# A change to a kernel

A Trainium2 kernel in raw Bass. Each change is traced through the code before it is run; then its result is given, and at the end why.

## The inputs

The reference program's inputs, by name, type and shape:

~~~text
x: float32 [4, 256, 512]
ctx_4096: float32 [4, 64, 512]
g_xattn: float32 [2]
g_ffn: float32 [2]
L0_xattn_Wq: float32 [512, 4096]
L0_xattn_bq: float32 [4096]
L0_xattn_Wkv: float32 [512, 2048]
L0_xattn_bkv: float32 [2048]
L0_xattn_Wo: float32 [4096, 512]
L0_xattn_bo: float32 [512]
L0_ffn_w_gate_up: float32 [2752, 512]
L0_ffn_w_down: float32 [512, 1376]
L1_xattn_Wq: float32 [512, 4096]
L1_xattn_Wk: float32 [512, 1024]
L1_xattn_Wv: float32 [512, 1024]
L1_xattn_Wo: float32 [4096, 512]
L1_xattn_q_norm_w: float32 [128]
L1_xattn_k_norm_w: float32 [128]
L1_ffn_base_W: float32 [512, 512]
L1_ffn_gate_W: float32 [28, 512]
L1_ffn_lora_A: float32 [28, 8, 512]
L1_ffn_lora_B: float32 [28, 512, 8]
~~~

## The kernel

This version passes the check below. Parts that the changes do not touch are left out, as marked.

~~~python
import math
import concourse.bass as bass
from concourse import mybir
from contextlib import ExitStack
F32 = mybir.dt.float32
F32R = mybir.dt.float32r
ALU = mybir.AluOpType
ACT = mybir.ActivationFunctionType
AX = mybir.AxisListType
PART = 128
BATCH, SEQ, HID = 4, 256, 512
CTX = 64
CH = HID // PART
NT = BATCH * SEQ // PART
HD = 128
NKV = 8
# ... lines 17 to 37 left out
class LayerNorm:
    def __init__(self, k, sem):
        self.k = k
        self.stats, self.mv, self.ms, self.rstd, self.xn, self.turned, self.hi_done, self.split = (
            sem("ln_" + n) for n in ("stats", "mv", "ms", "rstd", "xn", "turned", "hi", "split"))
    def dve_stats(self, dve, c, t):
        k, m = self.k, NT * c + t
        dve.bn_stats(k.ln_st[:, t, :], k.x[:, t, :]).then_inc(self.stats, 1)
        dve.wait_ge(self.stats, m + 1)
        dve.bn_aggr(k.ln_mv[:, t, :], k.ln_st[:, t, :]).then_inc(self.mv, 1)
    def pool_rstd(self, pool, c, t):
        k, m = self.k, NT * c + t
        pool.wait_ge(self.mv, m + 1)
        pool.tensor_scalar(k.ln_rs[:, t:t + 1], k.ln_mv[:, t, 1:2], LN_EPS, float(HD) if c == 0 else 1.0, ALU.add, ALU.mult)
        pool.tensor_scalar(k.ln_nb[:, t:t + 1], k.ln_mv[:, t, 0:1], -1.0, None, ALU.mult).then_inc(self.ms, 1)
        pool.wait_ge(self.ms, 2 * m + 1)
        pool.tensor_tensor(k.ln_rs[:, t:t + 1], k.ln_rs[:, t:t + 1], k.minus_half[:, 0:1], ALU.pow).then_inc(self.ms, 1)
        pool.wait_ge(self.ms, 2 * m + 2)
        pool.tensor_tensor(k.ln_nb[:, t:t + 1], k.ln_nb[:, t:t + 1], k.ln_rs[:, t:t + 1], ALU.mult).then_inc(self.rstd, 1)
    def act_norm(self, act, c, t):
        k, m = self.k, NT * c + t
        act.wait_ge(self.rstd, m + 1)
        if m >= 2:
            act.wait_ge(self.turned, m - 1)
        n = HID - 1 if c == 0 else HID
        act.activation(k.xn_tok[:, t % 2, 0:n], k.x[:, t, 0:n], ACT.Identity, bias=k.ln_nb[:, t:t + 1],
                       scale=k.ln_rs[:, t:t + 1]).then_inc(self.xn, 1)
    def pe_turn(self, pe, c, t, bank):
        k, m = self.k, NT * c + t
        pe.wait_ge(self.xn, m + 1)
        if m >= 2:
            pe.wait_ge(self.split, m - 1)
        for i in range(CH):
            last = pe.transpose(bank[:, i * PART:(i + 1) * PART], k.xn_tok[:, t % 2, i * PART:(i + 1) * PART], k.ident[:, :])
        last.then_inc(self.turned, 1)
    def act_hi(self, act, c, t, bank):
        k, m = self.k, NT * c + t
        act.wait_ge(self.turned, m + 1)
        act.activation(k.xnT[0][:, :, t * PART:(t + 1) * PART], bank.rearrange("p (c q) -> p c q", c=CH),
                       ACT.Copy).then_inc(self.hi_done, 1)
    def dve_lo(self, dve, c, t, bank):
        k, m = self.k, NT * c + t
        dve.wait_ge(self.hi_done, m + 1)
        dve.tensor_tensor(k.xnT[1][:, :, t * PART:(t + 1) * PART], bank.rearrange("p (c q) -> p c q", c=CH),
                          f(k.xnT[0][:, :, t * PART:(t + 1) * PART]), ALU.subtract).then_inc(self.split, 1)
def attn0_phase(nc, k, sem, ln):
    in_ctx, in_x, in_small, in_bo = sem("in_ctx"), [sem(f"in_x{t}") for t in range(4)], sem("in_small"), sem("in_bo")
    ident0, ident, gates, gbo_done, ctx_hi, ctx_lo, xn_one, bo_added = (
        sem(n) for n in ("ident0", "ident", "gates", "gbo", "ctx_hi", "ctx_lo", "xn_one", "bo_added"))
    kv_in, q_in, o_in, kv_hi, q_hi, o_hi, kv_lo, q_lo, o_lo, bias_in = (
        sem("a0_" + n) for n in ("kv_in", "q_in", "o_in", "kv_hi", "q_hi", "o_hi", "kv_lo", "q_lo", "o_lo", "bias_in"))
    q_row_set, q_shifted = sem("a0_q_row_set"), sem("a0_q_shifted")
    prep_full, prep_hi, prep_free, s_full, nb_ready, p_exp, p_rec, p_ready, pt_full, pt_hi, pt_lo, o_full, x_done = (
        sem("a0_" + n) for n in ("prep_full", "prep_hi", "prep_free", "s_full", "nb", "p_exp", "p_rec",
                                 "p_ready", "pt_full", "pt_hi", "pt_lo", "o_full", "x_done"))
    OWN_PREP = {0: [("vw", 1, 0)], 1: [("vw", 2, 0)], 2: [("vw", 3, 0)], 3: [("vw", 0, 1)],
                4: [("vw", 1, 1)], 5: [("vw", 2, 1)], 6: [("vw", 3, 1)]}
    NEXT_PREP = {3: [("kv", 0)], 7: [("kv", 1)], 8: [("wk", 0), ("wk", 1), ("wk", 2)], 9: [("wk", 3), ("wk", 4), ("wk", 5)],
                 10: [("wk", 6), ("wk", 7), ("vw", 0, 0)]}
    ORDER = sum((OWN_PREP.get(s, []) + NEXT_PREP.get(s, []) for s in range(NT + 3)), [])
    LAST_ORDER = sum(OWN_PREP.values(), [])
# ... lines 99 to 104 stand in the diff
    LAST = slice(HID - 1, HID)
    wq4, wo4 = [by_head(w[:, :]) for w in k.w_q0], [by_head(w[:, :]) for w in k.w_o0]
    wkv4 = [w[:, :].rearrange("p (c n) -> p c n", c=CH) for w in k.w_kv]
    ctx4 = [w[:, :].rearrange("p (c n) -> p c n", c=CH) for w in k.ctxT]
    raw_q4 = by_head(k.raw_q[:, :])
    s_bank, pt_bank, o_bank = [k.bank[3], k.bank[4]], k.bank[5], [k.bank[6], k.bank[7]]
# ... lines 111 to 113 left out
    arrived, hi_of, lo_of = {"kv": kv_in, "q": q_in, "o": o_in}, {"kv": kv_hi, "q": q_hi, "o": o_hi}, {"kv": kv_lo, "q": q_lo, "o": o_lo}
    def place(base, fill, nxt=True):
        if base is None:
            at = slot = HEAD_ORDER.index(fill)
        else:
# ... lines 119 to 126 stand in the diff
        return bank.rearrange("p (h b k) -> p h b k", h=2, b=BATCH)
    def head_bank(t):
        return (s_bank + o_bank)[t % 4]
    def ln_bank(t):
# ... lines 131 to 133 left out
    def piece(kind, i):
        n = width[kind] // CONV[kind]
# ... lines 136 to 140 left out
    def sync(sp):
        def weights(kind):
            sp.dma_start(raw[kind][:, :], k.d["w0" + kind][0:PART, :]).then_inc(arrived[kind], 16)
        sp.dma_start(k.xn_tok[:, :, :].rearrange("p a b -> p (a b)"), k.d["ctxT"]).then_inc(in_ctx, 16)
        weights("kv")
        weights("q")
# ... lines 147 to 155 stand in the diff
                sp.wait_ge(lo_of[kind], g * CONV[kind])
                sp.dma_start(raw[kind][:, :], k.d["w0" + kind][bass.ts(g, PART), :]).then_inc(arrived[kind], 16)
        sp.wait_ge(kv_lo, NKV * CONV["kv"])
        k.ffn0_gate_up(sp, 0)
        sp.wait_ge(prep_full, HEAD + FILLS * (NKV - 2) + ORDER.index(("wk", 7)) + 1)
        k.ffn0_gate_up(sp, 1)
        sp.wait_ge(q_lo, NKV * CONV["q"])
        k.ffn0_down(sp, 0)
        sp.wait_ge(o_lo, NKV * CONV["o"])
        k.ffn0_down(sp, 1)
    def gpsimd(pool):
        def hi_piece(kind, i):
            s = piece(kind, i)
            return pool.tensor_copy(wts[kind][0][:, s], raw[kind][:, s]).then_inc(hi_of[kind], 1)
        def lo_piece(kind, g, i):
            s = piece(kind, i)
            pool.wait_ge(hi_of[kind], CONV[kind] * g + i + 1)
            pool.tensor_tensor(wts[kind][1][:, s], raw[kind][:, s], f(wts[kind][0][:, s]), ALU.subtract).then_inc(lo_of[kind], 1)
        def next_ready(g, t):
            if t == 0:
                pool.wait_ge(q_in, 16 * g + 16)
            elif 3 <= t < 6:
                pool.wait_ge(q_shifted, CONV["q"] * g + t - 2)
            elif t == 6:
                pool.wait_ge(q_shifted, CONV["q"] * g + GH)
                pool.wait_ge(o_in, 16 * g + 16)
                pool.wait_ge(prep_full, HEAD + FILLS * (g - 1) + ORDER.index(("vw", 0, 1)) + 1)
            elif t == 7:
                pool.wait_ge(prep_full, HEAD + FILLS * (g - 1) + ORDER.index(("vw", 3, 1)) + 1)
        def next_split(g, t):
            if t == 0:
                q_last_row(pool).then_inc(q_row_set, 1)
            elif 3 <= t < 7:
                hi_piece("q", t - 3)
                if t == 6:
                    hi_piece("o", 0)
                lo_piece("q", g, t - 3)
                if t == 6:
                    lo_piece("o", g, 0)
            elif t == 7:
                for h in range(1, GH):
                    hi_piece("o", h)
                for h in range(1, GH):
                    lo_piece("o", g, h)
        def split_kv(g, used):
            pool.wait_ge(kv_in, 16 * g + 16)
            pool.wait_ge(prep_free, used)
            pool.tensor_tensor(k.bias[:, :], k.raw_kv[:, KVW:KVW + GH + 2], k.zeros[:, :], ALU.add).then_inc(bias_in, 1)
            for i in range(CONV["kv"]):
# ... lines 205 to 215 stand in the diff
                p = by_head(k.p0[:, t % 4, :])
# ... lines 217 to 228 stand in the diff
        pool.wait_ge(ident0, 1)
        pool.affine_select(out=k.ident[:, :], in_=k.ident[:, :], compare_op=ALU.not_equal, fill=1.0,
# ... lines 231 to 247 stand in the diff
        body(NKV - 1, False)
    def vector(dve):
        def head_kv_lo(i):
            p = piece("kv", i)
            dve.wait_ge(kv_hi, i + 1)
            dve.tensor_tensor(k.w_kv[1][:, p], k.raw_kv[:, p], f(k.w_kv[0][:, p]), ALU.subtract).then_inc(kv_lo, 1)
        def head_q_row():
# ... lines 255 to 257 left out
            dve.wait_ge(bias_in, 1)
            dve.tensor_copy(raw_q4[:, :, LAST], k.bias[:, 0:GH].unsqueeze(2))
        def head_q_shift(h):
            dve.tensor_scalar(raw_q4[:, h, 0:HID - 1], raw_q4[:, h, 0:HID - 1], k.q_last[:, h:h + 1], None,
                              ALU.add).then_inc(q_shifted, 1)
# ... lines 263 to 266 left out
        def prep(base, fill, nxt=True):
            (at, bank), kind = place(base, fill, nxt), fill[0]
            dve.wait_ge(prep_hi, at + 1)
            if kind == "kv":
                j = fill[1]
                last = dve.scalar_tensor_tensor(
                    out=k.kvT[1][:, j, :], in0=bank[:, 0:BATCH * CTX], scalar=k.bias[:, GH + j:GH + j + 1],
                    in1=f(k.kvT[0][:, j, :]), op0=ALU.add, op1=ALU.subtract)
            elif kind == "wk":
                c, hp = divmod(fill[1], 2)
                last = dve.tensor_tensor(wk_view(k.WK[1], c, hp), wk_bank(bank), f(wk_view(k.WK[0], c, hp)), ALU.subtract)
            else:
                _, h, pr = fill
                r = slice(64 * (h % 2), 64 * (h % 2) + 64)
                for bp in range(2):
                    last = dve.tensor_tensor(k.VW[1][r, h // 2, 2 * pr + bp, :], bank[64 * bp:64 * bp + 64, :],
                                             f(k.VW[0][r, h // 2, 2 * pr + bp, :]), ALU.subtract)
            last.then_inc(prep_free, 1)
        def row_sums(g, t):
            dve.wait_ge(p_exp, NT * g + t + 1)
# ... lines 287 to 298 stand in the diff
                    x_add(g, s - 4)
                    if not nxt and s - 4 <= LN_TILES:
                        dve.wait_ge(x_done, n - 3)
# ... lines 302 to 314 stand in the diff
                    dve.tensor_tensor(k.pT0[1][:, t % 2, :], pt_bank[:, 0:256], f(k.pT0[0][:, t % 2, :]),
                                      ALU.subtract).then_inc(pt_lo, 1)
                if not nxt and s == 1:
                    k.ffn0_w_hi(dve, 0)
                if not nxt and s >= 7:
                    ln.dve_lo(dve, 1, s - 7, ln_bank(s - 7))
            x_add(g, NT - 1)
        def stats(t):
            dve.wait_ge(in_x[t // 2], 16)
            ln.dve_stats(dve, 0, t)
# ... lines 325 to 330 left out
        bias_copy(dve).then_inc(bias_in, 1)
        for i in range(CONV["kv"]):
# ... lines 333 to 339 left out
        prep(None, ("kv", 0))
        stats(0)
        head_q_lo(2)
        head_q_lo(3)
        stats(1)
        prep(None, ("kv", 1))
        dve.wait_ge(in_small, 32)
        dve.scalar_tensor_tensor(out=k.qkw[:, :], in0=k.normw[:, 0:1], scalar=float(HD) ** 0.5, in1=k.normw[:, 1:2],
# ... lines 348 to 359 stand in the diff
            body(g, True)
        body(NKV - 1, False)
        ln.dve_lo(dve, 1, LN_TILES, ln_bank(LN_TILES))
    def scalar(act):
        def prep(base, fill, nxt=True):
            (at, bank), kind = place(base, fill, nxt), fill[0]
            act.wait_ge(prep_full, at + 1)
            if kind == "kv":
                j = fill[1]
                last = act.activation(k.kvT[0][:, j, :], bank[:, 0:BATCH * CTX], ACT.Identity,
                                      bias=k.bias[:, GH + j:GH + j + 1])
            elif kind == "wk":
                c, hp = divmod(fill[1], 2)
                last = act.activation(wk_view(k.WK[0], c, hp), wk_bank(bank), ACT.Copy)
            else:
                _, h, pr = fill
                r = slice(64 * (h % 2), 64 * (h % 2) + 64)
                for bp in range(2):
                    last = act.activation(k.VW[0][r, h // 2, 2 * pr + bp, :], bank[64 * bp:64 * bp + 64, :], ACT.Copy)
            last.then_inc(prep_hi, 1)
# ... lines 380 to 396 stand in the diff
                if s < NT:
                    act.wait_ge(nb_ready, n + 1)
                    for h in range(GH):
                        last = act.activation(k.p0[:, s % 4, h * CTX:(h + 1) * CTX],
# ... lines 401 to 406 stand in the diff
                    ln.act_norm(act, 1, s - 5)
                if not nxt and s >= 6:
                    ln.act_hi(act, 1, s - 6, ln_bank(s - 6))
        def head_hi(kind, i):
# ... lines 411 to 416 left out
        for i in range(CONV["kv"]):
            head_hi("kv", i)
        for h in range(GH):
            head_q_hi(h)
            if h == 1:
                act.wait_ge(bias_in, 1)
                prep(None, ("kv", 0))
# ... lines 424 to 443 stand in the diff
    def tensor(pe):
        def prep(base, fill, g, nxt=True):
            (at, bank), kind = place(base, fill, nxt), fill[0]
            if not (isinstance(at, int) and at < 3):
                pe.wait_ge(prep_free, at - 2)
            if kind == "kv":
                j = fill[1]
                if j == 0 and base is not None:
                    pe.wait_ge(kv_lo, CONV["kv"] * (g + 1))
                for c in range(CH):
                    if j == 0 and base is None and c % 2 == 0:
                        pe.wait_ge(kv_lo, c // 2 + 1)
                    last = mm3(pe, bank[:, 0:BATCH * CTX], [w[:, c, j * HD:(j + 1) * HD] for w in wkv4],
                               [w[:, c, :] for w in ctx4], c == 0, c == CH - 1)
            elif kind == "wk":
                c, hp = divmod(fill[1], 2)
                if fill[1] == 0:
                    pe.wait_ge(prep_free, place(base, ("kv", 0))[0] + 1)
                    if base is not None:
                        pe.wait_ge(q_lo, CONV["q"] * (g + 1))
                if base is None and c == 0:
                    pe.wait_ge(q_lo, 2 * hp + 2)
                for h in range(2):
                    last = mm3(pe, bank[:, h * 256:(h + 1) * 256],
                               [w[:, 2 * hp + h, c * PART:(c + 1) * PART] for w in wq4],
                               [w[:, 0, :] for w in k.kvT], True, True)
            else:
                _, h, pr = fill
                if (h, pr) == (0, 0):
                    pe.wait_ge(prep_free, place(base, ("kv", 1))[0] + 1)
                if pr == 0:
                    pe.wait_ge(o_lo, CONV["o"] * g + h + 1)
                last = mm3(pe, bank, [w[:, 1, pr * PART:(pr + 1) * PART] for w in k.kvT],
                           [w[:, h, :] for w in wo4], True, True)
            last.then_inc(prep_full, 1)
        def body(g, first, nxt):
# ... lines 480 to 499 stand in the diff
                    if not (first and t == 0):
                        pe.wait_ge(pt_lo, n - 2)
                    for hp in range(2):
                        last = pe.transpose(pt_bank[:, hp * PART:(hp + 1) * PART],
                                            k.p0[:, t % 4, hp * PART:(hp + 1) * PART], k.ident[:, :])
                    last.then_inc(pt_full, 1)
                if s >= 3:
                    t = s - 3
                    pe.wait_ge(pt_lo, n - 2)
                    if t == 0:
# ... lines 510 to 516 stand in the diff
                                   [w[:, hp, t // 2, :] for w in k.VW], hp == 0, hp == 1)
                    last.then_inc(o_full, 1)
                if not nxt and s in (6, 7):
                    pe.wait_ge(prep_free, base + OWN + s - 8)
                if not nxt and s >= 6:
                    ln.pe_turn(pe, 1, s - 6, ln_bank(s - 6))
        pe.wait_ge(ctx_lo, 1)
        prep(None, ("kv", 0), 0)
# ... lines 525 to 536 stand in the diff
        body(NKV - 1, False, False)
    return sync, gpsimd, vector, scalar, tensor
def ffn0_buffers(k, scope, sb, pair):
    k.raw_gu1 = sb(scope, "raw_gu1", [CH * 2 * PART])
    k.w_gu = [k.w_kv, pair(scope, "w_gu1", [CH * 2 * PART])]
# ... lines 542 to 580 left out
def ffn0_phase(nc, k, sem, ln):
# ... lines 582 to 584 left out
    h_hi, h_lo, o_full, x_done = sem("f0_h_hi"), sem("f0_h_lo"), sem("f0_o_full"), k.f0_x_done
    STEPS = [(half, i) for half in range(2) for i in range(IC)]
    raws = [k.raw_kv, k.raw_gu1]
    gate_bank, up_bank, o_bank = [k.bank[2], k.bank[0]], [k.bank[3], k.bank[1]], k.bank[4:8]
# ... lines 589 to 596 left out
    def ln_tiles(n):
        if 0 <= n < 3:
            return 1, 5 + n, o_bank[n]
        if IC + 1 <= n < IC + 5:
            return 2, n - IC - 1, o_bank[n - IC - 1]
# ... lines 602 to 612 left out
    def gpsimd(pool):
        for n, (half, i) in enumerate(STEPS):
# ... lines 615 to 619 left out
            if ln_tiles(n):
                ln.pool_rstd(pool, *ln_tiles(n)[:2])
        for t in (4, 5):
            ln.pool_rstd(pool, 2, t)
    def vector(dve):
# ... lines 625 to 630 left out
        for n, (half, i) in enumerate(STEPS):
# ... lines 632 to 636 left out
            dve.scalar_tensor_tensor(out=k.f_a[p, s, :], in0=k.f_tanh[p, s, :], scalar=1.0, in1=gate_bank[s][p, :],
                                     op0=ALU.add, op1=ALU.mult).then_inc(a_done, 1)
# ... lines 639 to 645 left out
            for m in DOWN.get(n, []):
                dn(m)
            if ln_tiles(n - 2):
                ln.dve_lo(dve, *ln_tiles(n - 2))
            if n == len(STEPS) - 1:
                k.attn1_split_q(dve)
            if i == IC - 1:
                for j in range(4):
                    dve.wait_ge(o_full, 4 * half + j + 1)
                    t = 4 * half + j
                    dve.scalar_tensor_tensor(out=k.x[:, t, :], in0=o_bank[j][:, :], scalar=k.gate[:, 2:3],
                                             in1=k.x[:, t, :], op0=ALU.mult, op1=ALU.add).then_inc(x_done, 1)
                    dve.wait_ge(x_done, t + 1)
# ... lines 659 to 662 left out
                    if half == 1 and j >= 2:
                        ln.dve_lo(dve, 2, t - 2, ln_bank(j - 2))
    def scalar(act):
# ... lines 666 to 674 left out
        for n, (half, i) in enumerate(STEPS):
            p = slice(0, width(i))
            act.wait_ge(gu_full, n + 1)
            act.activation(k.f_tanh[p, n % 2, :], gate_bank[n % 2][p, :], ACT.Tanh, scale=0.5).then_inc(tanh_done, 1)
            for m in DOWN.get(n, []):
                dn(m)
            hi(n)
            if ln_tiles(n - 1):
                ln.act_norm(act, *ln_tiles(n - 1)[:2])
            if ln_tiles(n - 2):
                ln.act_hi(act, *ln_tiles(n - 2))
        for j in range(2):
            ln.act_norm(act, 2, 4 + j)
        for j in range(2):
            ln.act_hi(act, 2, 4 + j, ln_bank(j))
    def tensor(pe):
        for n, (half, i) in enumerate(STEPS):
            w, s = width(i), n % 2
            pe.wait_ge(gu_wlo, n + 1)
            if n < 2:
                pe.wait_ge(ln.split, NT + 4 + n)
# ... lines 696 to 703 left out
            if ln_tiles(n - 2):
                ln.pe_turn(pe, *ln_tiles(n - 2))
            if i == IC - 1:
                if half == 0:
                    pe.wait_ge(dn_lo, IC)
                for j in range(4):
                    if j < 3 or half == 1:
                        pe.wait_ge(ln.split, 2 * NT + j + 1 if half == 1 else NT + 5 + j + 1)
                    for m in range(IC):
# ... lines 713 to 715 left out
                        last = mm3(pe, o_bank[j][:, :], [v[p, m, j * PART:(j + 1) * PART] for v in k.hT],
                                   [v[p, m, :] for v in k.w_dn], m == 0, m == IC - 1)
                    last.then_inc(o_full, 1)
                    if half == 1 and j in (1, 2):
                        pe.wait_ge(h_done, len(STEPS))
                        ln.pe_turn(pe, 2, 3 + j, ln_bank(j - 1))
    return sync, gpsimd, vector, scalar, tensor
def attn1_loads(k, sem):
# ... lines 724 to 727 left out
    def split_kv(dve):
        dve.wait_ge(k.a1_in["kv"], 16)
        dve.tensor_copy(k.w_kv[0][:, :], raw["kv"]).then_inc(k.a1_kv_whi, 2)
        dve.wait_ge(k.a1_kv_whi, 2)
        dve.tensor_tensor(k.w_kv[1][:, :], raw["kv"], f(k.w_kv[0][:, :]), ALU.subtract).then_inc(k.a1_kv_wlo, 2)
# ... lines 733 to 740 left out
    k.attn1_load, k.attn1_split_kv, k.attn1_split_q = load, split_kv, split_q
# ... lines 742 to 752 left out
def attn1_phase(nc, k, sem, ln):
# ... lines 754 to 767 left out
    CONV = {"kv": 2, "q": 4, "o": 4}
    KEYS, UNITS = SEQ + CTX, NKV * BATCH
# ... lines 770 to 781 left out
    def y_bank(b, kind, j=0, alone=False):
# ... lines 783 to 786 left out
        return by[((0, 8, 15, 23)[b] + order.index(name)) % 2]
    def x_bank(b, kind, j=0, alone=False):
# ... lines 789 to 792 left out
        return bx[(9 * b + order.index(name)) % 2]
    def ln_tiles(n):
        if not isinstance(n, int):
            return []
        return {1: [(2, 6), (2, 7)], UNITS - 2: [(3, 0), (3, 1)], UNITS - 1: [(3, 2), (3, 3)]}.get(n, [])
# ... lines 798 to 809 left out
    def piece(kind, i):
        n = cols[kind] // CONV[kind]
        return slice(i * n, (i + 1) * n)
    def weights(kind, g, i):
        s = piece(kind, i)
        if kind == "kv" and isinstance(g, int) and g == NKV:
            c = slice(2 * i, 2 * i + 2)
            return k.raw_ag[:, c, :], k.w_ag[0][:, c, 0:LR + NEXP], k.w_ag[1][:, c, 0:LR + NEXP]
        return raw[kind][:, s], flat[kind][0][:, s], flat[kind][1][:, s]
    def pieces(g, b):
        return {1: [("o", g, i) for i in range(CONV["o"])],
                3: [("kv", g + 1, i) for i in range(CONV["kv"])] + [("q", g + 1, i) for i in range(CONV["q"])]}.get(b, [])
    def loop(eng, body, tail):
        body(0, True, True)
        with eng.Fori(1, NKV - 1) as g:
            body(g, False, True)
        body(NKV - 1, False, False)
        tail(NKV * BATCH)
    ffn1 = Ffn1(k, sem, ln, free={"kv": kv_wlo, "q": q_wlo, "exp": exp_done, "scores": s_full, "w_kv": kv_full,
                                  "turned": t_split, "x": x_added, "whi": kv_whi}, conv=CONV, units=UNITS)
    def sync(sp):
        with sp.Fori(1, NKV) as g:
            for kind, src in (("o", "w1o"), ("kv", "w1kv"), ("q", "w1q")):
                sp.wait_ge(wlo[kind], g * CONV[kind])
                sp.dma_start(raw[kind][:, 0:cols[kind]], k.d[src][bass.ts(g, PART), :]).then_inc(arrived[kind], 16)
        for kind in ("kv", "q", "o"):
            sp.wait_ge(wlo[kind], NKV * CONV[kind])
            k.ffn1_load(sp, kind)
        ffn1.sp_stores(sp)
    def gpsimd(pool):
# ... lines 840 to 845 left out
        def body(g, first, nxt):
            for b in range(BATCH):
                n = BATCH * g + b
                pool.wait_ge(ssk_ready, n + 1)
                pool.tensor_tensor(k.rk[:, :], k.ssk[:, :], k.rms_eps[:, 0:3], ALU.add).then_inc(rk_ms, 1)
                pool.wait_ge(rk_ms, n + 1)
                pool.tensor_tensor(k.rk[:, :], k.rk[:, :], k.minus_half[:, 0:3], ALU.pow).then_inc(rk_ready, 1)
                for tile in ln_tiles(n):
                    ln.pool_rstd(pool, *tile)
                pool.wait_ge(ssq_ready, n + 1)
                pool.tensor_tensor(k.rq[:, :], k.ssq[:, :], k.rms_eps[:, :], ALU.add).then_inc(rq_ms, 1)
                pool.wait_ge(rq_ms, n + 1)
                pool.tensor_tensor(k.rq[:, :], k.rq[:, :], k.minus_half[:, 0:8], ALU.pow).then_inc(rq_ready, 1)
                p_scale(n, 1)
                p_scale(n, 2)
        pool.memset(k.rms_eps[:, :], HD * RMS_EPS)
        pool.memset(k.ssk[:, :], 1.0).then_inc(stats_set, 1)
        def tail(n):
            ffn1.pool_weights(pool)
            for t in range(4, NT):
                ln.pool_rstd(pool, 3, t)
        loop(pool, body, tail)
    def vector(dve):
        def w_lo(kind, g, i):
            src, hi, lo = weights(kind, g, i)
            dve.wait_ge(whi[kind], CONV[kind] * g + i + 1)
# ... lines 872 to 888 left out
        def x_add(u, b, j):
            t = 2 * ((b - 1) % BATCH) + j
            dve.wait_ge(d_full, 2 * u + j + 1)
            dve.scalar_tensor_tensor(out=k.x[:, t, :], in0=y_bank(b, "d", j)[:, :], scalar=k.gate[:, 1:2],
                                     in1=k.x[:, t, :], op0=ALU.mult, op1=ALU.add).then_inc(x_added, 1)
        def q_squares(n, tile):
            dve.wait_ge(q_copied, 2 * n + tile + 1)
            for i in range(4):
                q = k.q_raw[:, tile, i * HD:(i + 1) * HD]
                last = dve.tensor_tensor_reduce(k.dump[:, 4 * tile + i, :], q, q, 1.0, 0.0, ALU.mult, ALU.add,
# ... lines 899 to 929 left out
        def k_squares(g, b):
            if b % 2 == 0:
                dve.wait_ge(kc_copied, 2 * g + b // 2 + 1)
            for i in range(3 if b % 2 == 0 else 2):
                last = dve.tensor_tensor_reduce(k.dump[:, 2 * GH + i, :], k.k_raw[:, i, :], k.k_raw[:, i, :], 1.0, 0.0,
                                                ALU.mult, ALU.add, k.ssk[:, i:i + 1])
# ... lines 936 to 944 left out
        def body(g, first, nxt):
            for b in range(BATCH):
                n, prev = BATCH * g + b, not (first and b == 0)
                u, conv = n - 1, pieces(g, b)
                if prev:
                    for tile in ln_tiles(u)[1:]:
                        ln.dve_lo(dve, *tile, ln_bank(b - 1, 1))
# ... lines 952 to 955 left out
                if b % 2 == 1 and not (first and b == 1):
                    v_lo(g, b)
                if not (first and b == 1):
# ... lines 959 to 971 left out
                if not nxt and b >= 2:
# ... lines 973 to 1021 left out
                for tile in ln_tiles(n)[:1]:
                    ln.dve_lo(dve, *tile, ln_bank(b, 0))
                scale_p(n, 3)
        def tail(n):
# ... lines 1026 to 1028 left out
            ln.dve_lo(dve, *ln_tiles(u)[1], ln_bank(BATCH - 1, 1))
# ... lines 1030 to 1048 left out
            ln.dve_lo(dve, 3, 4, ffn1.ln_bank(4))
# ... lines 1050 to 1052 left out
            ln.dve_lo(dve, 3, 5, ffn1.ln_bank(5))
            ffn1.dve_out(dve, 1)
            for s in range(3, NT):
                if s in (4, 5):
                    ln.dve_lo(dve, 3, s + 2, ffn1.ln_bank(s + 2))
# ... lines 1058 to 1066 left out
        for g in range(NKV):
            body(g, g == 0, g < NKV - 1)
        tail(NKV * BATCH)
    def scalar(act):
# ... lines 1071 to 1097 left out
        def w_hi(kind, g, i):
            src, hi, _ = weights(kind, g, i)
# ... lines 1100 to 1115 left out
        def body(g, first, nxt):
            for b in range(BATCH):
                n, prev = BATCH * g + b, not (first and b == 0)
                u, conv = n - 1, pieces(g, b)
                if prev:
                    for tile in ln_tiles(u)[1:]:
                        ln.act_hi(act, *tile, ln_bank(b - 1, 1))
                    t_evac(u, b, 2)
                if not (first and b == 1):
# ... lines 1125 to 1129 left out
                if b == 1 and not first:
# ... lines 1131 to 1146 left out
                for late in ln_tiles(n):
                    ln.act_norm(act, *late)
# ... lines 1149 to 1164 left out
                for tile in ln_tiles(n)[:1]:
                    ln.act_hi(act, *tile, ln_bank(b, 0))
                exps(n, 3)
        def tail(n):
            u = n - 1
            ffn1.act_ag(act, 0)
            ln.act_hi(act, *ln_tiles(u)[1], ln_bank(BATCH - 1, 1))
# ... lines 1172 to 1179 left out
            ln.act_norm(act, 3, 4)
            pv_evac(u, 0, 1)
            ffn1.act_ag(act, 2)
            ln.act_norm(act, 3, 5)
# ... lines 1184 to 1186 left out
            ln.act_hi(act, 3, 4, ffn1.ln_bank(4))
            ln.act_norm(act, 3, 6)
            ln.act_hi(act, 3, 5, ffn1.ln_bank(5))
            for s in range(3, NT):
                if s in (4, 5):
                    ln.act_hi(act, 3, s + 2, ffn1.ln_bank(s + 2))
# ... lines 1193 to 1195 left out
                if s == 3:
                    ln.act_norm(act, 3, 7)
            ffn1.act_hgT(act, NT - 1)
        loop(act, body, tail)
    def tensor(pe):
        def turn(u, b, j, late=False):
# ... lines 1202 to 1208 left out
            if late:
                c, t = late
                pe.wait_ge(ln.split, NT * c + t + 1)
            elif j >= 2:
# ... lines 1213 to 1252 left out
        def scores(n, b, j):
# ... lines 1254 to 1256 left out
            if not (isinstance(n, int) and 4 * n + j < 2):
# ... lines 1258 to 1265 left out
                last = mm3(pe, y_bank(b, "kv")[:, tile * 256:tile * 256 + 256],
                           [w[:, c, t * PART:(t + 1) * PART] for w in k.xnT],
                           [w[:, c, :] for w in w_kv3], c == 0, c == CH - 1)
            if tile == 1:
                last.then_inc(kv_full, 1)
        def kv_proj(g, b, prev, deep):
            u = BATCH * g + b - 1
            if b == 0:
                pe.wait_ge(kv_wlo, CONV["kv"] * (g + 1))
# ... lines 1275 to 1282 left out
            if prev and late:
                pe.wait_ge(t_split, 6 * u + 2)
                ln.pe_turn(pe, *late[1], ln_bank(b - 1, 1))
# ... lines 1286 to 1288 left out
        def body(g, first, nxt):
            for b in range(BATCH):
                n, prev = BATCH * g + b, not (first and b == 0)
                u, deep = n - 1, not (first and b < 2)
                late = ln_tiles(n)
                if not (first and b == 1):
# ... lines 1295 to 1313 left out
                if b == 0:
                    pe.wait_ge(q_wlo, CONV["q"] * (g + 1))
# ... lines 1316 to 1341 left out
                if not prev:
                    pe.wait_ge(ln.split, 2 * NT + 6)
# ... lines 1344 to 1347 left out
                if prev:
                    if b == 1:
                        pe.wait_ge(o_wlo, CONV["o"] * (g + 1))
# ... lines 1351 to 1361 left out
                for tile in late[:1]:
                    pe.wait_ge(t_split, 6 * n + 1)
                    ln.pe_turn(pe, *tile, ln_bank(b, 0))
        def tail(n):
# ... lines 1366 to 1369 left out
            ln.pe_turn(pe, *late[1], ln_bank(BATCH - 1, 1))
# ... lines 1371 to 1387 left out
            ln.pe_turn(pe, 3, 4, ffn1.ln_bank(4))
            out(u, 0, 1)
            pe.wait_ge(x_added, 2 * n - 1)
            ln.pe_turn(pe, 3, 5, ffn1.ln_bank(5))
            ffn1.pe_low_rank(pe, 1)
            for s in range(3, NT):
                if s == 4:
                    pe.wait_ge(x_added, 2 * n)
                if s in (4, 5):
                    ln.pe_turn(pe, 3, s + 2, ffn1.ln_bank(s + 2))
# ... lines 1398 to 1405 left out
        loop(pe, body, tail)
    return sync, gpsimd, vector, scalar, tensor
def ffn1_loads(k, sem):
    k.f1_in = {"kv": k.a1_in["kv"], "q": k.a1_in["q"], "o": sem("f1_in_o")}
    def load(sp, kind):
# ... lines 1411 to 1413 left out
        elif kind == "q":
# ... lines 1415 to 1439 left out
class Ffn1:
    def __init__(self, k, sem, ln, free, conv, units):
        self.k, self.ln, self.free, self.conv, self.units = k, ln, free, conv, units
        (self.b_hi, self.b_lo, self.pad, self.ag_full, self.ag_out, self.o_full, self.t_full, self.t_hi, self.t_lo,
         self.x_done, self.stored, self.route, self.t_gap, self.exp_done, self.hg_done, self.iota_set) = (
            sem("f1_" + n) for n in ("b_hi", "b_lo", "pad", "ag_full", "ag_out", "o_full", "t_full", "t_hi", "t_lo",
                                     "x_done", "stored", "route", "gap", "exp", "hg_done", "iota"))
        self.o_bank = [k.bank[0], k.bank[2], k.bank[3]]
# ... lines 1448 to 1451 left out
    def sp_stores(self, sp):
        k = self.k
        for t in range(NT):
            sp.wait_ge(self.x_done, t + 1)
            sp.dma_start(k.out[t * PART:(t + 1) * PART, :], k.x[:, t, :]).then_inc(self.stored, 16)
        sp.wait_ge(self.stored, 16 * NT)
    def pool_weights(self, pool):
# ... lines 1459 to 1464 left out
        pool.iota(k.iota_i, pattern=[[1, NEXP]], base=0, channel_multiplier=0).then_inc(self.iota_set, 1)
# ... lines 1466 to 1508 left out
    def dve_out(self, dve, t):
        k = self.k
        dve.wait_ge(self.o_full, t + 1)
        dve.scalar_tensor_tensor(out=k.x[:, t, :], in0=self.o_bank[t % 3], scalar=k.gate[:, 3:4], in1=k.x[:, t, :],
                                 op0=ALU.mult, op1=ALU.add).then_inc(self.x_done, 1)
# ... lines 1514 to 1528 left out
    def pe_ag(self, pe, s):
        k = self.k
        tok = slice(s * PART, (s + 1) * PART)
        if s == 0:
            pe.wait_ge(self.pad, 1)
            pe.wait_ge(self.free["kv"], self.conv["kv"] * (NKV + 1))
# ... lines 1535 to 1537 left out
        pe.wait_ge(self.ln.split, 3 * NT + s + 1)
# ... lines 1539 to 1542 left out
    def pe_base(self, pe, s):
        k = self.k
        tok = slice(s * PART, (s + 1) * PART)
        if s == 0:
            pe.wait_ge(self.free["q"], self.conv["q"] * (NKV + 1))
        if s == 1:
            pe.wait_ge(self.free["exp"], 4 * self.units)
        if s >= 3:
            pe.wait_ge(self.x_done, s - 2)
# ... lines 1552 to 1585 left out
        k.gate_raw, k.gate = sb(stack, "gate_raw", [4]), sb(stack, "gate", [4])
# ... lines 1587 to 1596 left out
        ln = LayerNorm(k, sem)
# ... lines 1598 to 1609 left out
            k.bias, k.q_last, k.zeros = sb(scope, "bias", [GH + 2]), sb(scope, "q_last", [GH]), sb(scope, "zeros", [GH + 2])
# ... lines 1611 to 1697 left out
~~~

## The check

Each version is built for the chip and then run in the instruction-level simulator with its race detector on. The run must end, and the outputs must be finite and agree with the reference within bounds. A version can fail by a data race, a semaphore race, a deadlock, NaN or inf, wrong values, a read of memory that it has not written, or a refusal by the build. The simulator fills memory that was never written with NaN and refuses most reads of bytes that still belong to an earlier tile.

## Change 1, to the kernel above

~~~diff
--- before.py
+++ after.py
@@ -99,6 +99,7 @@
     FILLS, OWN = len(ORDER), len(LAST_ORDER)
     HEAD = FILLS - OWN
     LN_TILES = 4
+    EARLY = 4
     HEAD_WK = [("wk", 2 * c + hp) for hp in range(2) for c in range(CH)]
     HEAD_ORDER = [("kv", 0), ("kv", 1)] + HEAD_WK + [("vw", 0, 0)]
     CONV = {"kv": 2, "q": 4, "o": 4}
@@ -119,8 +120,17 @@
             i = (ORDER if nxt else LAST_ORDER).index(fill)
             at, slot = base + i, HEAD + i
         return at, k.bank[slot % 3]
-    def steps_fills(s, nxt):
-        return OWN_PREP.get(s, []) + (NEXT_PREP.get(s, []) if nxt else [])
+    def steps_fills(s, nxt, first=False):
+        own, more = OWN_PREP.get(s, []), NEXT_PREP.get(s, []) if nxt else []
+        if first and s == 3:
+            return own
+        if first and s == 4:
+            return NEXT_PREP[3] + own + more
+        return own + more
+    def late_tile(s, first):
+        return first and EARLY + s < NT
+    def late_bank(s):
+        return o_bank[s % 2]
     def wk_view(w, c, hp):
         return w[:, c, :, 2 * hp:2 * hp + 2, :].rearrange("p b h k -> p h b k")
     def wk_bank(bank):
@@ -147,9 +157,10 @@
         sp.dma_start(k.gate_raw[:, :], k.d["gates"].to_broadcast([PART, 4])).then_inc(in_small, 16)
         sp.dma_start(k.normw[:, :], k.d["normw"]).then_inc(in_small, 16)
         for i in range(4):
+            if i == 2:
+                weights("o")
             sp.dma_start(k.x[:, 2 * i:2 * i + 2, :],
                          k.d["x"][i * 256:(i + 1) * 256, :].rearrange("(t p) c -> p t c", p=PART)).then_inc(in_x[i], 16)
-        weights("o")
         sp.dma_start(k.bo[:, :], k.d["bo"].to_broadcast([PART, HID])).then_inc(in_bo, 16)
         with sp.Fori(1, NKV) as g:
             for kind in ("kv", "q", "o"):
@@ -205,11 +216,22 @@
                 hi_piece("kv", i)
             for i in range(CONV["kv"]):
                 lo_piece("kv", g, i)
+        BIAS = {0: [0, 1, 2], 1: [3, 4], 2: [5, 6], 3: [7]}
+        def split_o(i):
+            hi_piece("o", i)
+            lo_piece("o", 0, i)
         def body(g, nxt):
-            if nxt:
-                first = isinstance(g, int) and g == 0
-                split_kv(g + 1, 2 if first else HEAD + FILLS * (g - 1) + ORDER.index(("kv", 1)) + 1)
+            first = isinstance(g, int) and g == 0
+            if nxt and not first:
+                split_kv(g + 1, HEAD + FILLS * (g - 1) + ORDER.index(("kv", 1)) + 1)
+            if not nxt:
+                pool.wait_ge(gbo_done, 1)
             for t in range(NT):
+                if first and t < 2:
+                    split_o(t + 2)
+                    ln.pool_rstd(pool, 0, EARLY + 1 + t)
+                if first and t == 3:
+                    split_kv(1, 2)
                 if nxt:
                     next_ready(g + 1, t)
                 pool.wait_ge(p_rec, NT * g + t + 1)
@@ -217,12 +239,15 @@
                 pool.tensor_tensor(p, p, spread(k.rinv0[:, t % 4, :]), ALU.mult).then_inc(p_ready, 1)
                 if nxt:
                     next_split(g + 1, t)
-                elif t == 2:
+                if first and t == 1:
+                    ln.pool_rstd(pool, 0, NT - 1)
+                if not nxt and t == 4:
                     k.ffn0_w_lo(pool, 0)
-                elif t >= 3:
+                if not nxt and t >= 3:
                     ln.pool_rstd(pool, 1, t - 3)
-                if isinstance(g, int) and g == 0:
-                    pool.tensor_tensor(k.x[:, t, :], k.x[:, t, :], k.gbo[:, :], ALU.add).then_inc(bo_added, 1)
+                for m in BIAS.get(t, []) if not nxt else []:
+                    pool.wait_ge(x_done, NT * (NKV - 2) + m + 1)
+                    pool.tensor_tensor(k.x[:, m, :], k.x[:, m, :], k.gbo[:, :], ALU.add).then_inc(bo_added, 1)
         pool.memset(k.ident[:, :], 0.0).then_inc(ident0, 1)
         pool.memset(k.minus_half[:, :], -0.5)
         pool.memset(k.zeros[:, :], 0.0)
@@ -231,17 +256,12 @@
                            base=0, pattern=[[-1, PART]], channel_multiplier=1).then_inc(ident, 1)
         pool.wait_ge(ctx_lo, 1)
         pool.memset(k.xn_tok[:, :, LAST], SCALE).then_inc(xn_one, 1)
-        for t in range(NT):
+        for t in range(EARLY):
             ln.pool_rstd(pool, 0, t)
-            if t == 6:
-                pool.wait_ge(o_in, 16)
-                hi_piece("o", 0)
-                lo_piece("o", 0, 0)
-        for i in range(1, CONV["o"]):
-            hi_piece("o", i)
-            lo_piece("o", 0, i)
-        pool.wait_ge(gbo_done, 1)
-        pool.wait_ge(ln.xn, NT)
+        pool.wait_ge(o_in, 16)
+        split_o(0)
+        ln.pool_rstd(pool, 0, EARLY)
+        split_o(1)
         body(0, True)
         with pool.Fori(1, NKV - 1) as g:
             body(g, True)
@@ -287,12 +307,14 @@
             dve.reciprocal(k.rinv0[:, t % 4, :], k.sum0[:, t % 2, :]).then_inc(p_rec, 1)
         def x_add(g, t):
             dve.wait_ge(o_full, NT * g + t + 1)
-            if isinstance(g, int) and g == 0:
+            if isinstance(g, int) and g == 0 and t == 0:
+                dve.wait_ge(gates, 1)
+            if isinstance(g, int) and g == NKV - 1:
                 dve.wait_ge(bo_added, t + 1)
             dve.scalar_tensor_tensor(out=k.x[:, t, :], in0=o_bank[t % 2], scalar=k.gate[:, 0:1],
                                      in1=k.x[:, t, :], op0=ALU.mult, op1=ALU.add).then_inc(x_done, 1)
         def body(g, nxt):
-            base = HEAD + FILLS * g
+            base, first = HEAD + FILLS * g, isinstance(g, int) and g == 0
             for s in range(NT + 3):
                 n = NT * g + s
                 if s >= 4:
@@ -302,13 +324,17 @@
                         ln.dve_stats(dve, 1, s - 4)
                 if 1 <= s <= NT:
                     row_sums(g, s - 1)
-                fills = steps_fills(s, nxt)
+                if late_tile(s + 1, first):
+                    stats(EARLY + 1 + s)
+                fills = steps_fills(s, nxt, first)
                 if s < NT:
                     dve.wait_ge(s_full, n + 1)
                     dve.tensor_reduce(k.nb0[:, s % 2, :], by_head(s_bank[s % 2][:, 0:GH * CTX]), AX.X, ALU.max,
                                       negate=True).then_inc(nb_ready, 1)
                 for fill in fills:
                     prep(base, fill, nxt)
+                if late_tile(s, first):
+                    ln.dve_lo(dve, 0, EARLY + s, late_bank(s))
                 if 2 <= s < NT + 2:
                     t = s - 2
                     dve.wait_ge(pt_hi, n - 1)
@@ -348,12 +374,15 @@
                                  op0=ALU.mult, op1=ALU.mult)
         prep(None, HEAD_WK[0])
         stats(2)
-        for t in range(NT):
-            if t + 1 < NT:
-                prep(None, HEAD_WK[t + 1])
-            if t + 3 < NT:
+        prep(None, HEAD_WK[1])
+        for t in range(EARLY):
+            if t < 3:
+                prep(None, HEAD_WK[2 * t + 2])
+            if t < 2:
                 stats(t + 3)
             ln.dve_lo(dve, 0, t, head_bank(t))
+            if t < 3:
+                prep(None, HEAD_WK[2 * t + 3])
         prep(None, ("vw", 0, 0))
         body(0, True)
         with dve.Fori(1, NKV - 1) as g:
@@ -380,17 +409,20 @@
         def q_shift(g, h):
             if h == 0:
                 act.wait_ge(q_row_set, g + 1)
+                act.wait_ge(bias_in, g + 1)
                 act.activation(raw_q4[:, :, LAST], k.bias[:, 0:GH].unsqueeze(2), ACT.Copy)
             act.activation(raw_q4[:, h, 0:HID - 1], raw_q4[:, h, 0:HID - 1], ACT.Identity,
                            bias=k.q_last[:, h:h + 1]).then_inc(q_shifted, 1)
         def body(g, nxt):
-            base = HEAD + FILLS * g
+            base, first = HEAD + FILLS * g, isinstance(g, int) and g == 0
             for s in range(NT + 3):
                 n = NT * g + s
-                for fill in steps_fills(s, nxt):
+                for fill in steps_fills(s, nxt, first):
                     if fill[0] == "kv" and fill[1] == 0:
                         act.wait_ge(bias_in, g + 2)
                     prep(base, fill, nxt)
+                if late_tile(s, first):
+                    ln.act_hi(act, 0, EARLY + s, late_bank(s))
                 if 2 <= s < NT + 2:
                     act.wait_ge(pt_full, n - 1)
                     act.activation(k.pT0[0][:, s % 2, :], pt_bank[:, 0:256], ACT.Copy).then_inc(pt_hi, 1)
@@ -401,6 +433,8 @@
                                               s_bank[s % 2][:, h * CTX:(h + 1) * CTX], ACT.Exp,
                                               bias=k.nb0[:, s % 2, h:h + 1], accum_out=k.sum0[:, s % 2, h:h + 1])
                     last.then_inc(p_exp, 1)
+                if late_tile(s + 1, first):
+                    ln.act_norm(act, 0, EARLY + 1 + s)
                 if nxt and 3 <= s < 3 + GH:
                     q_shift(g + 1, s - 3)
                 if not nxt and 5 <= s <= LN_TILES + 5:
@@ -424,20 +458,22 @@
         prep(None, ("kv", 1))
         act.wait_ge(xn_one, 1)
         prep(None, HEAD_WK[0])
+        prep(None, HEAD_WK[1])
         ln.act_norm(act, 0, 0)
-        for t in range(NT):
-            if t + 1 < NT:
-                prep(None, HEAD_WK[t + 1])
-                ln.act_norm(act, 0, t + 1)
+        for t in range(EARLY):
+            if t < 3:
+                prep(None, HEAD_WK[2 * t + 2])
+            ln.act_norm(act, 0, t + 1)
             ln.act_hi(act, 0, t, head_bank(t))
-            if t == 3:
-                act.wait_ge(in_small, 32)
-                act.activation(k.gate[:, :], k.gate_raw[:, :], ACT.Tanh).then_inc(gates, 1)
+            if t < 3:
+                prep(None, HEAD_WK[2 * t + 3])
+        act.wait_ge(in_small, 32)
+        act.activation(k.gate[:, :], k.gate_raw[:, :], ACT.Tanh).then_inc(gates, 1)
+        prep(None, ("vw", 0, 0))
+        body(0, True)
         act.wait_ge(gates, 1)
         act.wait_ge(in_bo, 16)
         act.activation(k.gbo[:, :], k.bo[:, :], ACT.Copy, scale=k.gate[:, 0:1]).then_inc(gbo_done, 1)
-        prep(None, ("vw", 0, 0))
-        body(0, True)
         with act.Fori(1, NKV - 1) as g:
             body(g, True)
         body(NKV - 1, False)
@@ -480,20 +516,22 @@
             base = HEAD + FILLS * g
             for s in range(NT + 3):
                 n = NT * g + s
-                for fill in OWN_PREP.get(s, []):
-                    prep(base, fill, g, nxt)
-                for fill in NEXT_PREP.get(s, []) if nxt else []:
-                    prep(base, fill, g + 1)
+                for fill in steps_fills(s, nxt, first):
+                    prep(base, fill, g if fill in OWN_PREP.get(s, []) else g + 1, nxt)
                 if s < NT:
                     if s == 0:
                         pe.wait_ge(prep_free, base - 1)
                     if not (first and s < 2):
                         pe.wait_ge(p_exp, n - 1)
+                    if first:
+                        pe.wait_ge(ln.split, s + 1)
                     S, b = s_bank[s % 2][:, 0:GH * CTX], s // 2
                     for c in range(CH):
                         last = mm3(pe, S, [w[:, c, s * PART:(s + 1) * PART] for w in k.xnT],
                                    [w[:, c, b, :, :] for w in k.WK], c == 0, c == CH - 1)
                     last.then_inc(s_full, 1)
+                if late_tile(s, first):
+                    ln.pe_turn(pe, 0, EARLY + s, late_bank(s))
                 if 2 <= s < NT + 2:
                     t = s - 2
                     pe.wait_ge(p_ready, n - 1)
@@ -510,7 +548,9 @@
                         pe.wait_ge(prep_free, place(base, ("vw", 3, 0), nxt)[0] + 1)
                     if t == 4:
                         pe.wait_ge(prep_free, place(base, ("vw", 3, 1), nxt)[0] + 1)
-                    if not (first and t < 2):
+                    if first and t < 2:
+                        pe.wait_ge(ln.split, NT - 1 + t)
+                    else:
                         pe.wait_ge(x_done, n - 4)
                     for hp in range(2):
                         last = mm3(pe, o_bank[t % 2], [w[:, t % 2, hp * PART:(hp + 1) * PART] for w in k.pT0],
@@ -525,12 +565,14 @@
         prep(None, ("kv", 1), 0)
         pe.wait_ge(ident, 1)
         prep(None, HEAD_WK[0], 0)
-        for t in range(NT):
-            if t + 1 < NT:
-                prep(None, HEAD_WK[t + 1], 0)
+        prep(None, HEAD_WK[1], 0)
+        for t in range(EARLY):
+            if t < 3:
+                prep(None, HEAD_WK[2 * t + 2], 0)
             ln.pe_turn(pe, 0, t, head_bank(t))
+            if t < 3:
+                prep(None, HEAD_WK[2 * t + 3], 0)
         prep(None, ("vw", 0, 0), 0)
-        pe.wait_ge(ln.split, NT)
         body(0, True, True)
         with pe.Fori(1, NKV - 1) as g:
             body(g, False, True)
~~~

### Trace

1. Hunks in order.
   - Constants: `EARLY = 4`.
   - Helpers: `steps_fills` gains `first` and delays ("kv", 0) from step 3 to step 4; `late_tile`; `late_bank` (banks 6 and 7).
   - Sync: the "o" weights now load ahead of x pairs 2 and 3.
   - Pool body: `split_o`, late `rstd` tiles, `split_kv(1, 2)` at t=3, and the `gbo` add moved into the last group (`BIAS`).
   - Pool head: four rstds, o pieces 0 and 1, rstd 4. The `gbo_done` and `ln.xn` waits go.
   - Vector: `x_add` waits, late stats and `dve_lo`, a new head order.
   - Scalar: a `bias_in` wait in `q_shift`, late `act_hi` and `act_norm`, `gbo` built after `body(0)`.
   - Tensor: late turns, `ln.split` waits, a new head order.

2. Head order. After kv0 and kv1 (fills 0, 1), all three engines handle WK as 0, 1, 2, 3, …, 7 and then vw00, which are fills 2 to 10.
   - Tensor runs WK2, turn 0, WK3, WK4, turn 1, WK5, WK6, turn 2, WK7, turn 3.
   - Scalar puts norm 0 after WK1, then runs WK2, norm 1, hi 0, WK3, and so on; at t=3 it runs norm 4 and hi 3.
   - Vector runs WK2, stats 3, lo 0, WK3; WK4, stats 4, lo 1, WK5.
   - Does any norm need statistics queued behind it? Norm 3 (t=2) needs mv 4, from stats 3 at t=0. Norm 4 needs mv 5, from stats 4 at t=1, and turned 3, from turn 2.
   - Fill 9 waits prep_free 7, which is WK4's lo. No cycle appears.

3. Pool head. rstd 4 stands behind `pool.wait_ge(o_in, 16)`. The o transfer follows only initial loads on the sync queue in the printed lines and waits on nothing from Pool. `split_o(0)` gives o_lo 1, which vw00 needs; `split_o(1)` gives o_lo 2 for ("vw", 1, 0) at step 0. Both precede Pool's `body(0)`.

4. Body 0, step 0.
   - Vector runs stats 5, then reduces after s_full 1, preps vw10, then runs lo 4.
   - Tensor preps vw10, waits split 1, scores into bank 3, then turns tile 4 (xn 5, split 3) into bank 6.
   - Scalar preps, runs hi 4, exps, and norm 5, which needs rstd 6.
   - Pool at t=0 runs `split_o(2)` and `rstd(5)` before its p_rec wait, so norm 5 is reachable without step 1.

5. Steps 1 to 3.
   - Tensor's vw20 needs o_lo 3, ready at Pool t=0. vw30 at step 2 needs o_lo 4, from `split_o(3)` at Pool t=1.
   - Pool reaches t=1 after p_rec 1, which Vector gives in step 1 from Scalar's step 0 exps.
   - rstd 6 needs mv 7: stats 6 is in Vector step 1, right after row_sums(0).
   - rstd 7 comes after Pool's second multiply, which needs p_rec 2, from Vector step 2; stats 7 follows that row_sums directly.
   - Norm 7 is in Scalar step 2 and waits rstd 8 and turned 6 (turn 5, step 1). Scalar's earlier work in step 2 needs pt_full 1, hence p_ready 1, already given. Turn 7 in step 3 finds xn 8. No circle.

6. Banks. Head tiles 0 to 3 use banks 3, 4, 6, 7.
   - Tile 4 into bank 6 waits split 3 (tile 2 out); tile 5 into bank 7 waits split 4 (tile 3 out); tiles 6 and 7 wait split 5 and 6.
   - Could the first attention output overwrite a late tile? At t=0 the code waits `NT - 1 + t` = 7, so tile 6 has left bank 6. At t=1 it waits 8, so tile 7 has left bank 7.
   - Scores into 3 and 4 wait split 1 and 2. Scalar's reads precede each split through hi_done. Every crossing of engines is thus ordered at bank grain, as the Trainium skill's PSUM page asks.

7. Does an x write overtake `act_norm`, now that `pool.wait_ge(ln.xn, NT)` is gone? Group 0 writes x tile t only in `x_add`, after o_full t+1. Tensor issued that output after the scores for step t, which waited `ln.split` ≥ t+1, hence the norm of tile t. Vector's own bn_stats read was completed through mv and rstd in that chain. The read is ordered before the write.

8. Moved `split_kv`. At Pool t=3 it follows p_rec 3, which comes from Vector step 3 and needs nothing from Tensor step 4.
   - Tensor's kv0 fill at step 4 waits kv_lo 4, supplied there. kv0 still precedes vw11, matching `ORDER` (indices 4 and 5), and its argument is g+1 because it is not in `OWN_PREP[4]`.
   - q_row_set now arrives before the new bias. Can Scalar copy the old bias into the q row? `act.wait_ge(bias_in, g + 1)`, called with g=1, asks for 2 and closes that.
   - Pool's t=3 q_shifted 5 wait comes after split_kv, so there is no circle with Scalar step 3.
   - The body of `q_last_row` is left out. In Vector's head, `bias_in` is waited only before the bias copy itself.
   - Old bias readers are covered by prep_free 2.

9. The bias add in the last group. Tile m waits x_done 48+m+1, group 6's add of that tile (m=0: 49; m=7: 56). All come from Vector's body 6, so Pool is never waiting on group 7.
   - Vector's last `x_add` waits bo_added t+1. Pool gives 0 to 2 at t=0, 3 and 4 at t=1, 5 and 6 at t=2, 7 at t=3; Vector needs the first at step 4.
   - Pool's `ln.pool_rstd(pool, 1, 0)` at t=3 needs stats after x_add(7, 0), whose bo_added 1 is long given. p_rec 60 comes later in that same Vector step.
   - The sum still contains gbo once per tile, before the second normalisation.

10. Gate and gbo. Scalar writes the gate before `body(0)`; Vector waits `gates` at the first x_add. `gbo` is built after Scalar's body 0, and Pool waits `gbo_done` only in the last group. The allocation lines of `gbo` and `bo` are left out.

11. `ffn0_w_lo` moves from t=2 to t=4. The `ffn0_w_hi` call that feeds it stands in Vector step 1, which depends on no later Pool trip in the printed lines. The bodies are left out.

12. Weighing. No failing interleaving was found. The riskiest new access is the late transposes in the output banks, closed by `pe.wait_ge(ln.split, NT - 1 + t)`. The next is the delayed bias, closed by the added `bias_in` wait. The residue is in omitted helpers and allocations. The forecast is that the version passes.

Verdict before the run: it passes the check (chance of passing: 82 in 100).

### Result

The version passed the check.

## Why change 1 passed

A near version failed with a data race:

~~~text
RaceCondition: Single-core race (core 0)
READ(bias) without proper synchronization with prior op WRITE(bias) which is Pool instruction #55, but this READ is only synchronized with Pool instructions through #53.
Prior Instruction I-287 :  PL TensorTensor wait:S[a0_prep_free]>=2 out=[dt.float32@bias_set:[[6, 128], [1, 6]]] in=[dt.float32@raw_kv_set+1024:[[1030, 128], [1, 6]], dt.float32@zeros_set:[[6, 128], [1, 6]]] op=AluOpType.add  update:S[a0_bias_in]++1
Current Instruction I-4849 : ACT Activation wait:S[a0_q_row_set]>=2 out=[dt.float32@raw_q_set+511:[[2048, 128], [512, 4]]] in=[dt.float32@bias_set:[[6, 128], [1, 4]], 0, 1, 0] func=ActivationFunctionType.Copy 
~~~

From that version to this one:

~~~diff
--- before.py
+++ after.py
@@ -247,5 +247,5 @@
                     ln.pool_rstd(pool, 1, t - 3)
                 for m in BIAS.get(t, []) if not nxt else []:
-                    pool.wait_ge(x_done, NT * (NKV - 1) + m + 1)
+                    pool.wait_ge(x_done, NT * (NKV - 2) + m + 1)
                     pool.tensor_tensor(k.x[:, m, :], k.x[:, m, :], k.gbo[:, :], ALU.add).then_inc(bo_added, 1)
         pool.memset(k.ident[:, :], 0.0).then_inc(ident0, 1)
@@ -308,4 +308,6 @@
         def x_add(g, t):
             dve.wait_ge(o_full, NT * g + t + 1)
+            if isinstance(g, int) and g == 0 and t == 0:
+                dve.wait_ge(gates, 1)
             if isinstance(g, int) and g == NKV - 1:
                 dve.wait_ge(bo_added, t + 1)
@@ -408,4 +410,5 @@
             if h == 0:
                 act.wait_ge(q_row_set, g + 1)
+                act.wait_ge(bias_in, g + 1)
                 act.activation(raw_q4[:, :, LAST], k.bias[:, 0:GH].unsqueeze(2), ACT.Copy)
             act.activation(raw_q4[:, h, 0:HID - 1], raw_q4[:, h, 0:HID - 1], ACT.Identity,
@@ -465,8 +468,8 @@
             if t < 3:
                 prep(None, HEAD_WK[2 * t + 3])
+        act.wait_ge(in_small, 32)
+        act.activation(k.gate[:, :], k.gate_raw[:, :], ACT.Tanh).then_inc(gates, 1)
         prep(None, ("vw", 0, 0))
         body(0, True)
-        act.wait_ge(in_small, 32)
-        act.activation(k.gate[:, :], k.gate_raw[:, :], ACT.Tanh).then_inc(gates, 1)
         act.wait_ge(gates, 1)
         act.wait_ge(in_bo, 16)
~~~

The place most exposed is the group-1 bias. Pool's `split_kv(1, 2)` now runs at t=3 of group 0, while `q_last_row(pool).then_inc(q_row_set, 1)` runs at t=0. `q_row_set` at 2 therefore no longer implies that the new bias is written.

Scalar's `q_shift(1, 0)`, in its step 3, copies `k.bias[:, 0:GH]` into the last q column. In this version it also passes `act.wait_ge(bias_in, g + 1)`. With g=1 that asks for 2: the head's `bias_copy(dve)` gives 1 and `split_kv(1, 2)` gives 2.

The near version lacked only this line at that place, and its message names the pair. The Pool write of `bias` that updates `a0_bias_in` is #55, while the Activation waiting `S[a0_q_row_set]>=2` was synchronised with Pool only through #53. That #53 is the end of the last `pool_rstd`, seen through norm 7, is likely.

The rule is the message's own: a read must be synchronised with the prior write. The Trainium skill agrees that engines order each other only through semaphores. No circle arises, because `split_kv(1, 2)` precedes Pool's t=3 `q_shifted` wait and depends only on earlier Scalar steps. On a chip (not run), the near version could copy group 0's bias.

The trace in hindsight. The forecast was right. Step 8 decided it: it asked whether Scalar could copy the old bias and closed the question with the added `bias_in` wait at 2, the access that the near run reports. Step 12 ranked the late transposes above it, though the near run failed at the bias.

Step 9 is false as worded: "Pool is never waiting on group 7". In group 7 Pool waits `p_rec` 57 to 64; only its bias-add waits, `x_done` 49 to 56, belong to group 6.

Step 8's claim that `prep_free` 2 covers old bias readers rests partly on left-out lines, since the call of `head_q_row` is not printed. Steps 10 and 11 rest on left-out allocations and bodies. The pass settles these doubts for the simulator only.

To carry over. When a producer is moved later on its queue, check each consumer that was covered by another increment of that queue: here `q_row_set` stopped covering the bias write, and the reader now waits for `bias_in` itself.
